# Reordering GpSimd work in the cross-attention loop and moving the first gather indices of the expert stage from ScalarE to GpSimd

A Trainium2 kernel in raw Bass, reviewed for correctness before it was run.

## The reference

~~~python
import numpy as np
import jax
import jax.numpy as jnp
def _softmax(x, axis=-1):
    return jax.nn.softmax(x, axis=axis)
def _gelu(x):
    return jax.nn.gelu(x, approximate=True)
def _silu(x):
    return jax.nn.silu(x)
def _sigmoid(x):
    return jax.nn.sigmoid(x)
def _layernorm(x, axis=-1, eps=1e-05):
    m = jnp.mean(x, axis=axis, keepdims=True)
    v = jnp.var(x, axis=axis, keepdims=True)
    return (x - m) / jnp.sqrt(v + eps)
def _scatter_add(tgt, idx, src, axis=0):
    return tgt.at[idx].add(src)
def _segment_sum(src, seg, n):
    return jax.ops.segment_sum(src, seg, n)
kernel_name = 'mk_decoder_preln_d1_seqx_r4_3c2e36'
def setup_inputs(seed: int=0):
    np.random.seed(seed)
    _w = jnp.asarray
    def _rec_inputs():
        import jax
        import jax.numpy as jnp
        _rk = jax.random.key(seed)
        x = -0.0005207 + 1.001 * jax.random.normal(jax.random.fold_in(_rk, 1), (8, 256, 512), jnp.float32)
        _lenS = 256 - jax.random.randint(jax.random.fold_in(_rk, 7), (8,), 0, max(1, 256 // 4) + 1, jnp.int32)
        _lenS2 = 256 - jax.random.randint(jax.random.fold_in(_rk, 8), (8,), 0, max(1, 256 // 4) + 1, jnp.int32)
        _ctx_2048P = jax.random.normal(jax.random.fold_in(_rk, 12), (8, 16, 512), jnp.float32)
        _ctx_2048c = jax.random.dirichlet(jax.random.fold_in(_rk, 512), 0.3 * jnp.ones((16,), jnp.float32), (8, 256))
        _ctx_2048t = jnp.einsum('bsk,bkd->bsd', _ctx_2048c, _ctx_2048P)
        _ctx_2048t = _ctx_2048t * jax.lax.rsqrt(jnp.mean(jnp.square(_ctx_2048t)) + 1e-12) * 0.953939
        ctx_2048 = -5.72187e-05 + 0.999849 * (_ctx_2048t + 0.3 * jax.random.normal(jax.random.fold_in(_rk, 612), (8, 256, 512), jnp.float32))
        _validS = jnp.arange(256)[None, :] < _lenS[:, None]
        _validS2 = jnp.arange(256)[None, :] < _lenS2[:, None]
        _causal = jnp.tril(jnp.ones((256, 256), dtype=bool))
        mask_BxSx4224_bf0 = jnp.logical_not(jnp.ones((8, 256, 1056), dtype=bool))
        return (x, ctx_2048, mask_BxSx4224_bf0)
    x, ctx_2048, mask_BxSx4224_bf0 = _rec_inputs()
    def _L0_attn_setup():
        import jax, jax.numpy as jnp
        import numpy as np
        HIDDEN = 512
        HEADS = 16
        HEAD_DIM = HIDDEN // HEADS
        NEG = -10000000000.0
        key = jax.random.key(seed)
        k1, k2, k3 = jax.random.split(key, 3)
        x = jax.random.normal(k1, (2, 512, HIDDEN), dtype=jnp.float32)
        w_qkv = jax.random.normal(k2, (HIDDEN, 3 * HIDDEN), dtype=jnp.float32) / np.sqrt(HIDDEN)
        w_out = jax.random.normal(k3, (HIDDEN, HIDDEN), dtype=jnp.float32) / np.sqrt(HIDDEN)
        return {'x': x, 'w_qkv': w_qkv, 'w_out': w_out}
    _L0_attn_all = _L0_attn_setup()
    _L0_attn_in = {k: v for k, v in _L0_attn_all.items() if k in ('w_qkv', 'w_out')}
    del _L0_attn_all
    def _L0_xattn_setup():
        import jax, jax.numpy as jnp
        import numpy as np
        import math
        DIM = 512
        B, Q_LEN, KV_LEN = (8, 128, 1024)
        key = jax.random.key(seed)
        ks = jax.random.split(key, 8)
        x = jax.random.normal(ks[0], (B, Q_LEN, DIM), dtype=jnp.float32)
        mask = jnp.zeros((B, Q_LEN, KV_LEN + Q_LEN), dtype=bool)
        k_cache = jax.random.normal(ks[1], (B, KV_LEN, DIM), dtype=jnp.float32)
        v_cache = jax.random.normal(ks[2], (B, KV_LEN, DIM), dtype=jnp.float32)
        scale = 1.0 / math.sqrt(DIM)
        wq = jax.random.normal(ks[3], (DIM, DIM), dtype=jnp.float32) * scale
        wk = jax.random.normal(ks[4], (DIM, DIM), dtype=jnp.float32) * scale
        wv = jax.random.normal(ks[5], (DIM, DIM), dtype=jnp.float32) * scale
        wo = jax.random.normal(ks[6], (DIM, DIM), dtype=jnp.float32) * scale
        return {'x': x, 'mask': mask, 'k_cache': k_cache, 'v_cache': v_cache, 'wq': wq, 'wk': wk, 'wv': wv, 'wo': wo}
    _L0_xattn_all = _L0_xattn_setup()
    _L0_xattn_in = {k: v for k, v in _L0_xattn_all.items() if k in ('wq', 'wk', 'wv', 'wo')}
    del _L0_xattn_all
    def _L0_ffn_setup():
        import jax, jax.numpy as jnp
        import numpy as np
        B, S, H, E = (4, 512, 512, 8)
        key = jax.random.key(seed)
        k_x, k_wg, k_w, k_b = jax.random.split(key, 4)
        x = jax.random.normal(k_x, (B, S, H), dtype=jnp.float32)
        wg = jax.random.normal(k_wg, (H, E), dtype=jnp.float32) * (1.0 / np.sqrt(H))
        W = jax.random.normal(k_w, (E, H, H), dtype=jnp.float32) * (1.0 / np.sqrt(H))
        b = jax.random.normal(k_b, (E, H), dtype=jnp.float32) * 0.01
        return {'x': x, 'wg': wg, 'W': W, 'b': b}
    _L0_ffn_all = _L0_ffn_setup()
    _L0_ffn_in = {k: v for k, v in _L0_ffn_all.items() if k in ('wg', 'W', 'b')}
    del _L0_ffn_all
    return {'x': x, 'ctx_2048': ctx_2048, 'mask_BxSx4224_bf0': mask_BxSx4224_bf0, 'L0_attn_w_qkv': _L0_attn_in['w_qkv'], 'L0_attn_w_out': _L0_attn_in['w_out'], 'L0_xattn_wq': _L0_xattn_in['wq'], 'L0_xattn_wk': _L0_xattn_in['wk'], 'L0_xattn_wv': _L0_xattn_in['wv'], 'L0_xattn_wo': _L0_xattn_in['wo'], 'L0_ffn_wg': _L0_ffn_in['wg'], 'L0_ffn_W': _L0_ffn_in['W'], 'L0_ffn_b': _L0_ffn_in['b']}
def reference(x, ctx_2048, mask_BxSx4224_bf0, L0_attn_w_qkv, L0_attn_w_out, L0_xattn_wq, L0_xattn_wk, L0_xattn_wv, L0_xattn_wo, L0_ffn_wg, L0_ffn_W, L0_ffn_b):
    import jax
    import jax.numpy as jnp
    def _L0_attn_ref(x, w_qkv, w_out):
        import jax, jax.numpy as jnp
        import numpy as np
        HIDDEN = 512
        HEADS = 16
        HEAD_DIM = HIDDEN // HEADS
        NEG = -10000000000.0
        b, s, _ = x.shape
        qkv = x @ w_qkv
        qkv = qkv.reshape(b, s, 3, HEADS, HEAD_DIM)
        q, k, v = (qkv[:, :, 0], qkv[:, :, 1], qkv[:, :, 2])
        scale = jnp.sqrt(jnp.float32(HEAD_DIM)).astype(x.dtype)
        q = q / scale
        scores = jnp.einsum('bqhd,bkhd->bhqk', q, k)
        causal_mask = jnp.arange(s)[:, None] >= jnp.arange(s)[None, :]
        scores = jnp.where(causal_mask[None, None], scores, NEG)
        attn = jax.nn.softmax(scores, axis=-1)
        out = jnp.einsum('bhqk,bkhd->bqhd', attn, v).reshape(b, s, HIDDEN)
        return out @ w_out
    def _L0_xattn_ref(x, mask, k_cache, v_cache, wq, wk, wv, wo):
        import jax, jax.numpy as jnp
        import numpy as np
        import math
        DIM = 512
        B, Q_LEN, KV_LEN = (8, 128, 1024)
        q = jnp.einsum('bsd,ed->bse', x, wq)
        k_new = jnp.einsum('bsd,ed->bse', x, wk)
        v_new = jnp.einsum('bsd,ed->bse', x, wv)
        k = jnp.concatenate([k_cache, k_new], axis=1)
        v = jnp.concatenate([v_cache, v_new], axis=1)
        scale = 1.0 / math.sqrt(q.shape[-1])
        scores = jnp.einsum('bqd,bkd->bqk', q, k) * scale
        attn = jax.nn.softmax(scores, axis=-1)
        out = jnp.einsum('bqk,bkd->bqd', attn, v)
        return jnp.einsum('bqd,ed->bqe', out, wo)
    def _L0_ffn_ref(x, wg, W, b):
        import jax, jax.numpy as jnp
        import numpy as np
        B, S, H, E = (4, 512, 512, 8)
        Bv, Sv, Hv = x.shape
        Ev = W.shape[0]
        xt = x.reshape(-1, Hv)
        logits = xt @ wg
        probs = jax.nn.softmax(logits, axis=-1)
        idx = jnp.argmax(probs, axis=-1)
        gate = jnp.take_along_axis(probs, idx[:, None], axis=1)
        onehot = jax.nn.one_hot(idx, Ev, dtype=x.dtype)
        expert_out = jnp.einsum('nh,eoh->neo', xt, W) + b[None, :, :]
        combine = onehot * gate
        out = jnp.einsum('ne,neo->no', combine, expert_out)
        return out.reshape(Bv, Sv, Hv)
    x = x + _L0_attn_ref(_layernorm(x, axis=-1), L0_attn_w_qkv, L0_attn_w_out)
    x = x + _L0_xattn_ref(_layernorm(x, axis=-1), mask_BxSx4224_bf0, ctx_2048, ctx_2048, L0_xattn_wq, L0_xattn_wk, L0_xattn_wv, L0_xattn_wo)
    x = x + _L0_ffn_ref(_layernorm(x, axis=-1), L0_ffn_wg, L0_ffn_W, L0_ffn_b)
    return x
_drawn_inputs = setup_inputs
def setup_inputs(seed=0):
    import zlib
    import numpy as np
    out = dict(_drawn_inputs(seed))
    spreads = {}
    factors = {'L0_ffn_b': 8.0}
    for name, (base, spread) in spreads.items():
        noise = np.random.default_rng([zlib.crc32(name.encode()), seed]).standard_normal(out[name].shape)
        drawn = base * np.exp(spread * noise) if base else spread * noise
        out[name] = jnp.asarray(drawn.astype(out[name].dtype))
    for name, factor in factors.items():
        out[name] = (out[name] * factor).astype(out[name].dtype)
    return out
~~~

## The kernel before

This version passed the check below.

Parts that the change does not touch are left out, as marked.

~~~python
from contextlib import ExitStack
import concourse.bass as bass
from concourse import mybir
F32 = mybir.dt.float32
F32R = mybir.dt.float32r
BF16 = mybir.dt.bfloat16
I32 = mybir.dt.int32
U32 = mybir.dt.uint32
ALU = mybir.AluOpType
ACT = mybir.ActivationFunctionType
AX = mybir.AxisListType
P = 128
B, S, D = 8, 256, 512
DC = D // P
TB = S // P
NT = B * TB
H, HD = 16, 32
HG = P // HD
G = H // HG
E = 8
STAGED = 3
EPS = 1e-5
NEG = -1e10
BIG = 3e38
# ... lines 25 to 38 left out
def self_attention(nc, ident, x, w_qkv, w_out, x1, xin, xr, x1_out, x1_last_out, x1_first_in, stage, stage_in, next_weights):
    scale = float(HD) ** -0.5
    GH = G // 2
    HEAD_IN = 16 * 3
    NPROB, NPT = 4, 4
    STRIP = 352
    V_AT = {0: 0, 3: 128, 1: 192, 2: 288}
    with ExitStack() as cx:
        sb = lambda n, s, d=F32: cx.enter_context(nc.sbuf_tensor(n, s, d))
        ps = lambda n, s: cx.enter_context(nc.psum_tensor(n, s, F32))
        sem = lambda n: cx.enter_context(nc.semaphore(n))
# ... lines 50 to 65 left out
        with ExitStack() as early:
            raw = early.enter_context(nc.sbuf_tensor("a_raw", [P, 4, DC, D], F32))
# ... lines 68 to 84 left out
        SLOTS = {0: ["q3"], 2: ["k3"], 4: ["w0"], 5: ["w1", "X0"], 6: ["X1"], 7: ["y0"], 8: ["y1"], 9: ["q0"], 10: ["k0"],
                 11: ["q1", "k1"], 12: ["u0"], 13: ["u1"], 14: ["q2"], 15: ["k2"]}
        OWN, LATE = ("q3", "k3", "w0", "w1"), ("y0", "y1")
        ORDER = [j for s in sorted(SLOTS) for j in SLOTS[s]]
        PROLOGUE = ["X0", "X1", "q0", "k0", "q1", "k1", "q2", "k2", "u0", "u1"]
        assert sorted(PROLOGUE) == sorted(j for j in ORDER if j not in OWN + LATE)
        JOBS, HI_JOBS = len(ORDER), len(ORDER) - len(LATE)
        assert JOBS % 2 == 0
        T_LAG, LO_LAG, RINV_LAG, AV_LAG, R_LAG, ON_LAG, OT_LAG = 2, 3, 3, 4, 5, 6, 7
        LO_JOB_LAG = 1
        EPILOGUE_SLOTS = 10
        SPLIT_AT = {"X0": 0, "q0": 1, "q2": 2}
# ... lines 97 to 246 left out
        CONSTS = 9
# ... lines 248 to 477 left out
class Routing:
    SLOTS_OF = B * S
    ROWS = E * SLOTS_OF + (E + 3) * P
    STEPS = 9
    def __init__(self, nc, cx):
        sb = lambda n, s, d=F32: cx.enter_context(nc.sbuf_tensor("r_" + n, s, d))
        sem = lambda n: cx.enter_context(nc.semaphore("r_" + n))
        self.table = nc.dram_tensor("slots", [self.ROWS, 2], I32).ap()
# ... lines 486 to 495 left out
        self.ranks_ps = cx.enter_context(nc.psum_tensor("r_ranks", [P, TB + 1, E], F32))
# ... lines 497 to 500 left out
    CONSTS = 8
# ... lines 502 to 572 left out
def cross_attention(nc, ident, routing, x1, x1_out, x1_last_out, x1_first_in, ctx, wv, wo, wg, x2n, x2n_out, xin, xr, x2_sb, xn3_sb, bias, bias_sb, bias_in, stage, stage_in, w, expert_in):
    scale = float(D) ** -0.5
    RING = 7
    KEYS = 2 * S
    KC = KEYS // P
    with ExitStack() as cx:
        sb = lambda n, s, d=F32: cx.enter_context(nc.sbuf_tensor("b_" + n, s, d))
        sem = lambda n: cx.enter_context(nc.semaphore("b_" + n))
# ... lines 581 to 598 left out
        ring = [cx.enter_context(nc.psum_tensor(f"b_bank{i}", [P, D], F32)) for i in range(RING)]
        w_in = stage_in + [sem("wo_in")]
        wg_in, x_in, xr_in, c_in = (sem(n) for n in ("wg_in", "x_in", "xr_in", "c_in"))
        x2_out, xn3_out = x2n_out
        consts, unused_done, init_in = sem("consts"), sem("unused_done"), sem("init_in")
        tick, tick_pool = sem("tick"), sem("tick_pool")
        ln_dve, ln_rstd, xn_ready = sem("ln_dve"), sem("ln_rstd"), sem("xn_ready")
        ln3_dve, ln3_rstd, xn3_ready = sem("ln3_dve"), sem("ln3_rstd"), sem("xn3_ready")
        job_done, job_hi, job_ev = sem("job_done"), sem("job_hi"), sem("job_ev")
        c_hi, c_split = sem("c_hi"), sem("c_split")
        max_done, mx_done, ex_done, rinv_done = sem("max_done"), sem("mx_done"), sem("ex_done"), sem("rinv_done")
        ORDER = ("X0 X1 s0 s1 C0 C1 q0 q1 p0 p1 q2 q3 o0 o1 o2 o3 k0 y0 y1 k1 k2 k3 v0 Y0 Y1 v1 l0 l1").split()
        FRONT = "XCqkv"
        LAST = [j for j in ORDER if j[0] not in FRONT]
        PROLOGUE = ("wq0 wq1 wq2 wq3 wk0 wk1 X0 X1 wk2 wk3 q0 q1 C0 C1 q2 q3 wv0 wv1 k0 k1 wv2 wv3 k2 k3 wo0 v0 wo1 v1 "
                    "wo2 wo3").split()
        ev_jobs = lambda js: [j for j in js if j[0] != "s"]
        hi_jobs = lambda js: [j for j in js if j[0] not in "syYl"]
        def order(n):
            return ORDER if not isinstance(n, int) or n < B - 1 else LAST
        def count(j, n, kind):
            if isinstance(n, int) and n < 0:
                return kind(PROLOGUE).index(j)
            return len(kind(PROLOGUE)) + n * len(kind(ORDER)) + kind(order(n)).index(j)
        done_at = lambda j, n: count(j, n, list) + 1
        ev_at = lambda j, n: count(j, n, ev_jobs) + 1
        hi_at = lambda j, n: count(j, n, hi_jobs) + 1
        def has_routing(n):
            return not isinstance(n, int) or n > 0
        def route_after(n):
            return "q3" if order(n) is ORDER else "p1"
        def bank(j, n):
            if isinstance(n, int) and n < 0:
                return ring[PROLOGUE.index(j) % RING]
            return ring[(len(PROLOGUE) + order(n).index(j)) % RING]
        assert len(ORDER) % RING == 0
        def parts_of(j, n):
            b, i = bank(j, n), int(j[-1])
            toks = slice(i * P, (i + 1) * P)
            chunked = b[:, :].rearrange("p (c n) -> p c n", c=DC)
            return {"w": lambda: (wt_hi[j[1]][:, i, :], wt_lo[j[1]][:, i, :], b[:, :]),
                    "X": lambda: (xt_hi[:, :, toks], xt_lo[:, :, toks], chunked),
                    "C": lambda: (kt_hi[:, :, toks], kt_lo[:, :, toks], chunked),
                    "q": lambda: (qt_hi[:, i, :], qt_lo[:, i, :], b[:, 0:S]),
                    "k": lambda: (kt_hi[:, i, S:], kt_lo[:, i, S:], b[:, 0:S]),
                    "v": lambda: (v_hi[:, TB + i, :], v_lo[:, TB + i, :], b[:, :]),
                    "p": lambda: (pt_hi[:, 2 * i:2 * i + 2, :], pt_lo[:, 2 * i:2 * i + 2, :],
                                  b[:, :].rearrange("p (c n) -> p c n", c=2)),
                    "o": lambda: (ot_hi[:, i, :], ot_lo[:, i, :], b[:, 0:S])}[j[0]]()
        block = cx.enter_context(nc.Block())
        @block.sync
        def _(sp):
            chunks = lambda t: t.rearrange("(c p) n -> p c n", p=P)
            sp.dma_start(cin[:], batch_rows(ctx, 0)).then_inc(c_in, 16)
            sp.wait_ge(unused_done, 2)
            sp.dma_start(routing.table.rearrange("(p k) c -> p k c", p=P), unused[:]).then_inc(init_in, 16)
            sp.dma_start(raw[2][:], chunks(wv)).then_inc(w_in[2], 16)
            sp.dma_start(raw[3], chunks(wo)).then_inc(w_in[3], 16)
            sp.wait_ge(x1_out, 16 * (B - 1))
            sp.wait_ge(x1_last_out, 16)
            sp.dma_start(xr[:], batch_rows(x1, 0)).then_inc(xr_in, 16)
            sp.dma_start(wg_sb[:], chunks(wg)).then_inc(wg_in, 16)
            sp.wait_ge(xn_ready, TB)
            sp.dma_start(xin[:], batch_rows(x1, 1)).then_inc(x_in, 16)
            sp.wait_ge(c_split, 1)
            sp.wait_ge(job_done, done_at("C1", -1))
            sp.dma_start(cin[:], batch_rows(ctx, 1)).then_inc(c_in, 16)
            for i, n in enumerate("qkv"):
                sp.wait_ge(job_done, done_at(f"w{n}3", -1))
                sp.dma_start(stage[i][:], w[i].rearrange("(c p) h -> p c h", p=P)).then_inc(expert_in[i], 16)
            sp.wait_ge(job_done, done_at("wo3", -1))
            sp.dma_start(bias_sb[:], bass.AP(tensor=bias.tensor, offset=bias.offset, ap=[[0, P], [1, E * D]]))\
                .then_inc(bias_in, 16)
            def batch(n, more, load):
                if load:
                    sp.wait_ge(xn_ready, (n + 2) * TB)
                    sp.dma_start(xin[:], batch_rows(x1, n + 2)).then_inc(x_in, 16)
                    sp.wait_ge(c_split, n + 2)
                    sp.wait_ge(job_done, done_at("C1", n))
                    sp.dma_start(cin[:], batch_rows(ctx, n + 2)).then_inc(c_in, 16)
                sp.wait_ge(job_ev, ev_at("y1", n))
                sp.dma_start(batch_rows(x2n[:, 0:D], n), x2_sb[:]).then_inc(x2_out, 16)
                if more:
                    sp.dma_start(xr[:], batch_rows(x1, n + 1)).then_inc(xr_in, 16)
                sp.wait_ge(xn3_ready, (n + 1) * TB)
                sp.dma_start(batch_rows(x2n[:, D:], n), xn3_sb[:]).then_inc(xn3_out, 16)
            batch(0, True, True)
            with sp.Fori(1, B - 2) as n:
                batch(n, True, True)
            batch(B - 2, True, False)
            batch(B - 1, False, False)
        @block.gpsimd
        def _(pool):
            nc.gpsimd.memset(expo[:], -0.5).then_inc(consts, 1)
            pool.wait_ge(consts, 1)
            def rstd_ln2(k):
                pool.wait_ge(ln_dve, k * 5 + 5)
                nc.gpsimd.tensor_tensor(rstd[:, 0, :], veps[:, 0, :], expo[:], ALU.pow).then_inc(ln_rstd, 1)
            def rstd_ln3(k):
                pool.wait_ge(ln3_dve, k * 5 + 5)
                nc.gpsimd.tensor_tensor(rstd[:, 1, :], veps[:, 1, :], expo[:], ALU.pow).then_inc(ln3_rstd, 1)
            nc.gpsimd.memset(unused[:], 0).then_inc(unused_done, 1)
            pool.wait_ge(unused_done, 1)
            nc.gpsimd.iota(unused[:, :, 0], pattern=[[1, Routing.ROWS // P]], base=B * S, channel_multiplier=Routing.ROWS // P)\
                .then_inc(unused_done, 1)
            rstd_ln2(0)
            routing.constants(nc, pool)
            rstd_ln2(1)
            rstd_ln3(0)
            rstd_ln2(2)
            pool.wait_ge(init_in, 16)
            with pool.Fori(1, B - 2) as n:
                rstd_ln3(n)
                routing.store_entries(nc, pool, tick_pool, n - 1, True)
                rstd_ln2(n + 2)
            rstd_ln3(B - 2)
            routing.store_entries(nc, pool, tick_pool, B - 3, True)
            routing.store_entries(nc, pool, tick_pool, B - 2, True)
            rstd_ln3(B - 1)
        @block.scalar
        def _(act):
            def hi_part(j, n):
                act.wait_ge(job_done, done_at(j, n))
                hi, _, src = parts_of(j, n)
                nc.scalar.copy(hi, src).then_inc(job_hi, 1)
            def ctx_hi(k):
                act.wait_ge(c_in, 16 * (k + 1))
                nc.scalar.copy(v_hi[:, 0:TB, :], cin[:]).then_inc(c_hi, 1)
            for j in PROLOGUE:
                hi_part(j, -1)
                if j == "C1":
                    ctx_hi(0)
            def batch(n):
                for j in order(n):
                    if j[0] == "s":
                        q = int(j[1])
                        act.wait_ge(mx_done, n * TB + q + 1)
                        nc.scalar.activation(prob[:, q, :], bank(j, n)[:, :], ACT.Exp, scale=scale,
                                             bias=nmax[:, q:q + 1], accum_out=rsum[:, q:q + 1]).then_inc(ex_done, 1)
                    if j in hi_jobs(order(n)):
                        hi_part(j, n)
                    if j == route_after(n) and has_routing(n):
                        routing.exponentials(nc, act, n - 1)
                    if j == "o3" and order(n) is ORDER:
                        ctx_hi(n + 1)
            batch(0)
            with act.Fori(1, B - 1) as n:
                batch(n)
            batch(B - 1)
        @block.tensor
        def _(pe):
            def wait_bank(j, n):
                if isinstance(n, int) and n < 0:
                    before, of = PROLOGUE.index(j) - RING, -1
                    if before < 0:
                        return
                    last = PROLOGUE[before]
                else:
                    before = order(n).index(j) - RING
                    if before >= 0:
                        last, of = order(n)[before], n
                    elif isinstance(n, int) and n == 0:
                        last, of = PROLOGUE[before], -1
                    else:
                        last, of = ORDER[before], n - 1
                if last[0] == "s":
                    pe.wait_ge(ex_done, of * TB + int(last[1]) + 1)
                else:
                    pe.wait_ge(job_ev, ev_at(last, of))
            def job(j, n):
                wait_bank(j, n)
                b, i = bank(j, n), int(j[-1])
                toks = slice(i * P, (i + 1) * P)
                rows = slice(i * P, (i + 1) * P)
                chunks = range(DC)
                if j[0] == "w":
                    if i == 0:
                        pe.wait_ge(w_in["qkvo".index(j[1])], 16)
                    for c in chunks:
                        m = nc.tensor.transpose(b[:, c * P:(c + 1) * P], raw["qkvo".index(j[1])][:, c, rows], ident[:])
                elif j[0] in "XCY":
                    if j == "X0":
                        pe.wait_ge(xn_ready, (n + 2) * TB)
                    if j == "C0":
                        pe.wait_ge(c_in, 16 * (n + 2))
                    if j[0] == "Y":
                        pe.wait_ge(xn3_ready, n * TB + i + 1)
                    src = {"X": xn, "C": cin, "Y": xn3_sb}[j[0]]
                    for c in chunks:
                        m = nc.tensor.transpose(b[:, c * P:(c + 1) * P], src[:, i, c * P:(c + 1) * P], ident[:])
                elif j[0] in "qk":
                    if j == "q0":
                        pe.wait_ge(job_ev, ev_at("X1", n))
                    if isinstance(n, int) and n < 0 and i == 0:
                        pe.wait_ge(job_ev, ev_at(f"w{j[0]}3", n))
                    m = three_pass(nc.tensor.matmul, b[:, 0:S],
                                   ([wt_hi[j[0]][:, c, rows] for c in chunks], [wt_lo[j[0]][:, c, rows] for c in chunks]),
                                   ([xt_hi[:, c, :] for c in chunks], [xt_lo[:, c, :] for c in chunks]))
                elif j[0] == "v":
                    if isinstance(n, int) and n < 0 and i == 0:
                        pe.wait_ge(job_ev, ev_at("wv3", n))
                    m = three_pass(nc.tensor.matmul, b[:, :],
                                   ([xt_hi[:, c, toks] for c in chunks], [xt_lo[:, c, toks] for c in chunks]),
                                   ([wt_hi["v"][:, c, :] for c in chunks], [wt_lo["v"][:, c, :] for c in chunks]))
                elif j[0] == "s":
                    if i == 0:
                        pe.wait_ge(job_ev, ev_at("k3", n - 1))
                    m = three_pass(nc.tensor.matmul, b[:, :],
                                   ([qt_hi[:, c, toks] for c in chunks], [qt_lo[:, c, toks] for c in chunks]),
                                   ([kt_hi[:, c, :] for c in chunks], [kt_lo[:, c, :] for c in chunks]))
                elif j[0] == "p":
                    pe.wait_ge(ex_done, (n + 1) * TB)
                    for k in range(2):
                        for q in range(TB):
                            m = nc.tensor.transpose(b[:, (k * TB + q) * P:(k * TB + q + 1) * P],
                                                    prob[:, q, (2 * i + k) * P:(2 * i + k + 1) * P], ident[:])
                elif j[0] == "o":
                    if i == 0:
                        pe.wait_ge(job_ev, ev_at("p1", n))
                        pe.wait_ge(c_split, n + 1)
                    keys = range(KC)
                    m = three_pass(nc.tensor.matmul, b[:, 0:S],
                                   ([v_hi[:, k, rows] for k in keys], [v_lo[:, k, rows] for k in keys]),
                                   ([pt_hi[:, k, :] for k in keys], [pt_lo[:, k, :] for k in keys]))
                elif j[0] == "y":
# ... lines 824 to 946 left out
def mixture_of_experts(nc, ident, routing, x2n, x2n_out, w, bias_sb, bias_in, out, stage, expert_in):
    N = B * S
    BLOCKS = NT + E - 1
    AHEAD = 4
    BEHIND = 5
    RX = 6
    FIRST = 5
    YB = 3
    RING = 7
    W_JOBS = E * DC
    assert (BLOCKS - FIRST) % RX == 0 and RX % YB == 0 and FIRST > YB and RX > BEHIND
    assert STAGED * DC * D == RX * 2 * D and RX % STAGED == 0
    assert E * Routing.SLOTS_OF + (BLOCKS + AHEAD - N // P) * P <= Routing.ROWS
    with ExitStack() as cx:
        sb = lambda n, s, d=F32: cx.enter_context(nc.sbuf_tensor("c_" + n, s, d))
        sem = lambda n: cx.enter_context(nc.semaphore("c_" + n))
        wt_hi, wt_lo = sb("wt_hi", [P, DC, E * D], F32R), sb("wt_lo", [P, DC, E * D], F32R)
        xt_hi, xt_lo = sb("xt_hi", [P, 2, D], F32R), sb("xt_lo", [P, 2, D], F32R)
        y_sb = sb("y_sb", [P, YB, D])
        upto = sb("upto", [P, E, E])
        full_i, full = sb("full_i", [P, NT], I32), sb("full", [P, NT])
        block_i, block_no = sb("block_i", [P, BLOCKS + AHEAD], I32), sb("block_no", [P, BLOCKS + AHEAD])
        first_i, first = sb("first_i", [P, E], I32), sb("first", [P, E])
        number = sb("number", [P, E])
        over, blocks = sb("over", [P, E, NT]), sb("blocks", [P, E])
        cum, end, skip = sb("cum", [P, E, E]), sb("end", [P, E]), sb("skip", [P, E])
        past, owner = sb("past", [P, BLOCKS + AHEAD, E]), sb("owner", [P, BLOCKS + AHEAD])
        owner_i = sb("owner_i", [P, BLOCKS + AHEAD], I32)
        at, at_sum, at_i = sb("at", [P, BLOCKS + AHEAD, E]), sb("at_sum", [P, BLOCKS + AHEAD]), sb("at_i", [P, BLOCKS + AHEAD], I32)
        tab = sb("tab", [P, BLOCKS + AHEAD, 2], I32)
        gather_no, scatter_no = sb("gather_no", [P, RX, 1], U32), sb("scatter_no", [P, RX, 1], U32)
        ring = [cx.enter_context(nc.psum_tensor(f"c_bank{i}", [P, D], F32)) for i in range(RING)]
        t_ps, y_ps = ring[0:2], ring[2:4]
        w_in = expert_in
        rows_in, out_done = [sem(f"rows_in{i}") for i in range(RX)], [sem(f"out_done{i}") for i in range(RX)]
        tab_in = [sem(f"tab_in{i}") for i in range(RX)]
        consts, route, at_done = sem("consts"), sem("route"), sem("at_done")
        owner_done, tick_pool, tick_act = sem("owner_done"), sem("tick_pool"), sem("tick_act")
        w_done, w_hi_done, w_split = sem("w_done"), sem("w_hi_done"), sem("w_split")
        gather_no_done, scatter_no_done = sem("gather_no_done"), sem("scatter_no_done")
        t_done, xt_hi_done, xt_done = sem("t_done"), sem("xt_hi_done"), sem("xt_done")
        y_done, bias_done, fin_done = sem("y_done"), sem("bias_done"), sem("fin_done")
        block = cx.enter_context(nc.Block())
        CONSTS = 9
        def rows(k, columns):
            place, part = divmod(k % RX, RX // STAGED)
            return stage[(E + place) % STAGED][:].rearrange("p c n -> p (c n)")[:, part * 2 * D + columns.start:part * 2 * D + columns.stop]
        def blocks_loop(engine, step):
            for k in range(FIRST):
                step(0, k)
            with engine.Fori(0, (BLOCKS - FIRST) // RX) as i:
                for k in range(FIRST, FIRST + RX):
                    step(i, k)
        def number_of(i, k):
            return i * RX + k
        def turn(i, k):
            return i + k // RX
        def column(t, i, k, c):
            return t[:, k, c:c + 1] if isinstance(i, int) else t[:, bass.ds(i * RX + k, 1), c]
        @block.sync
        def _(sp):
            for e in range(E):
                if e >= STAGED:
                    sp.wait_ge(w_done, (e - STAGED + 1) * DC)
                    sp.dma_start(stage[e % STAGED][:], w[e].rearrange("(c p) h -> p c h", p=P)).then_inc(w_in[e % STAGED], 16)
            sp.wait_ge(routing.entries_in, 16 * NT)
            sp.wait_ge(at_done, 1)
            def entries(i, k):
                m = number_of(i, k)
                if k >= RX:
                    sp.wait_ge(tab_in[k % RX], 16 * turn(i, k))
                row = sp.value_load(at_i[0:1, m:m + 1] if isinstance(m, int) else at_i[0:1, bass.ds(m, 1)],
                                    min_val=0, max_val=Routing.ROWS - P)
                place = tab[:, m, :] if isinstance(m, int) else tab[:, bass.ds(m, 1), :].rearrange("p o c -> p (o c)")
                sp.dma_start(place, routing.table[bass.ds(row, P), :]).then_inc(tab_in[k % RX], 16)
            alone = RX + (BLOCKS + AHEAD) % RX
            for k in range(alone):
                entries(0, k)
            with sp.Fori(0, (BLOCKS + AHEAD - alone) // RX) as i:
                for k in range(alone, alone + RX):
                    entries(i, k)
        @block.gpsimd
        def _(pool):
            nc.gpsimd.memset(upto[:], 1.0).then_inc(consts, 1)
            nc.gpsimd.iota(full_i[:], pattern=[[P, NT]], base=0, channel_multiplier=0).then_inc(consts, 1)
            nc.gpsimd.iota(block_i[:], pattern=[[1, BLOCKS + AHEAD]], base=0, channel_multiplier=0).then_inc(consts, 1)
            nc.gpsimd.iota(first_i[:], pattern=[[Routing.SLOTS_OF, E]], base=0, channel_multiplier=0).then_inc(consts, 1)
            pool.wait_ge(consts, 4)
            nc.gpsimd.affine_select(out=upto[:], in_=upto[:], compare_op=ALU.is_ge, fill=0.0, base=0,
                                    pattern=[[1, E], [-1, E]], channel_multiplier=0).then_inc(consts, 1)
            nc.gpsimd.tensor_copy(full[:], full_i[:]).then_inc(consts, 1)
            nc.gpsimd.tensor_copy(block_no[:], block_i[:]).then_inc(consts, 1)
            nc.gpsimd.tensor_copy(first[:], first_i[:]).then_inc(consts, 1)
            nc.gpsimd.memset(at[:], 0.0).then_inc(consts, 1)
            routing.store_entries(nc, pool, tick_pool, B - 1, False)
            for s in x2n_out:
                pool.wait_ge(s, 16 * B)
            def gather(i, k):
                m = number_of(i, k)
                if isinstance(i, int) and k < RX and k % (RX // STAGED) == 0:
                    pool.wait_ge(w_done, (E - STAGED + 1 + k // (RX // STAGED)) * DC)
                pool.wait_ge(gather_no_done, m + 1)
                pool.sem_inc(tick_pool, 1)
                pool.indirect_dma_start(rows(k, slice(0, 2 * D)), None, x2n,
                                        bass.IndirectOffsetOnAxis(ap=gather_no[:, k % RX, :], axis=0),
                                        bounds_check=N - 1, oob_is_err=False).then_inc(rows_in[k % RX], 16)
            def scatter(i, k):
                m = number_of(i, k)
                pool.wait_ge(fin_done, m + 1)
                pool.wait_ge(scatter_no_done, m + 1)
                pool.sem_inc(tick_pool, 1)
                pool.indirect_dma_start(out, bass.IndirectOffsetOnAxis(ap=scatter_no[:, k % RX, :], axis=0),
                                        y_sb[:, k % YB, :], None, bounds_check=N - 1, oob_is_err=False)\
                    .then_inc(out_done[k % RX], 16)
            def step(i, k):
                gather(i, k)
                if k >= BEHIND:
                    scatter(i, k - BEHIND)
            blocks_loop(pool, step)
            for m in range(BLOCKS - BEHIND, BLOCKS):
                scatter(0, m)
            for k in range(BLOCKS - RX, BLOCKS):
                pool.wait_ge(out_done[k % RX], 16 * (turn(0, k) + 1))
        @block.scalar
        def _(act):
            routing.exponentials(nc, act, B - 1)
            for e in range(E):
                for c in range(DC):
                    i = e * DC + c
                    act.wait_ge(w_done, i + 1)
                    nc.scalar.copy(wt_hi[:, c, e * D:(e + 1) * D], ring[i % RING][:, :]).then_inc(w_hi_done, 1)
            def gather_numbers(i, k):
                act.wait_ge(tab_in[k % RX], (turn(i, k) + 1) * 16)
                act.sem_inc(tick_act, 1)
                nc.scalar.copy(gather_no[:, k % RX, :], column(tab, i, k, 0)).then_inc(gather_no_done, 1)
            def scatter_numbers(i, k):
                nc.scalar.copy(scatter_no[:, k % RX, :], column(tab, i, k, 0)).then_inc(scatter_no_done, 1)
            for m in range(AHEAD):
                gather_numbers(0, m)
            def step(i, k):
                m = number_of(i, k)
                act.wait_ge(t_done, m + 1)
                nc.scalar.copy(xt_hi[:, k % 2, :], t_ps[k % 2][:, :]).then_inc(xt_hi_done, 1)
                gather_numbers(i, k + AHEAD)
                if k >= 1:
                    scatter_numbers(i, k - 1)
            blocks_loop(act, step)
            scatter_numbers(0, BLOCKS - 1)
        @block.tensor
        def _(pe):
            def w_job(i):
                e, c = divmod(i, DC)
                if c == 0:
                    pe.wait_ge(w_in[e % STAGED], 16 * (e // STAGED + 1))
                if i >= RING:
                    pe.wait_ge(w_split, i - RING + 1)
                for o in range(DC):
                    m = nc.tensor.transpose(ring[i % RING][:, o * P:(o + 1) * P],
                                            stage[e % STAGED][:, o, c * P:(c + 1) * P], ident[:])
                m.then_inc(w_done, 1)
            for i in range(DC):
                w_job(i)
            routing.count(nc, pe, B - 1)
            for i in range(DC, W_JOBS):
                w_job(i)
            pe.wait_ge(owner_done, 1)
            pe.wait_ge(w_split, W_JOBS)
            def transposes(i, k):
                m = number_of(i, k)
                pe.wait_ge(rows_in[k % RX], (turn(i, k) + 1) * 16)
                if k >= 2:
                    pe.wait_ge(xt_done, m - 1)
                for c in range(DC):
                    t = nc.tensor.transpose(t_ps[k % 2][:, c * P:(c + 1) * P],
                                            rows(k, slice(D + c * P, D + (c + 1) * P)), ident[:])
                t.then_inc(t_done, 1)
            def product(i, k):
                m = number_of(i, k)
                e = pe.value_load(owner_i[0:1, bass.ds(m, 1)] if not isinstance(m, int) else owner_i[0:1, m:m + 1],
                                  min_val=0, max_val=E - 1)
                pe.wait_ge(xt_done, m + 1)
                if k >= 2:
                    pe.wait_ge(bias_done, m - 1)
                y = three_pass(nc.tensor.matmul, y_ps[k % 2][:, :],
                               ([xt_hi[:, k % 2, c * P:(c + 1) * P] for c in range(DC)],
                                [xt_lo[:, k % 2, c * P:(c + 1) * P] for c in range(DC)]),
                               ([wt_hi[:, c, bass.ds(e * D, D)] for c in range(DC)],
                                [wt_lo[:, c, bass.ds(e * D, D)] for c in range(DC)]))
                y.then_inc(y_done, 1)
            def step(i, k):
                transposes(i, k)
                if k >= 1:
                    product(i, k - 1)
            blocks_loop(pe, step)
            product(0, BLOCKS - 1)
        @block.vector
        def _(dve):
            steps = [0]
            def then(instruction):
                steps[0] += 1
                instruction.then_inc(route, 1)
                dve.wait_ge(route, steps[0])
            routing.choose(nc, dve, B - 1)
            routing.place_tokens(nc, dve, B - 1)
            dve.wait_ge(consts, CONSTS)
            then(nc.vector.tensor_tensor(number[:], routing.next[:], first[:], ALU.subtract))
            then(nc.vector.tensor_tensor(over[:], free_ap(number[:], 0, [[1, E], [0, NT]]),
                                         free_ap(full[:], 0, [[0, E], [1, NT]]), ALU.is_gt))
            then(nc.vector.tensor_reduce(blocks[:], over[:], AX.X, ALU.add))
            nc.vector.tensor_scalar(skip[:], blocks[:], -float(P), float(Routing.SLOTS_OF), ALU.mult, ALU.add)\
                .then_inc(route, 1)
            steps[0] += 1
            then(nc.vector.tensor_tensor(cum[:], upto[:], free_ap(blocks[:], 0, [[0, E], [1, E]]), ALU.mult))
            then(nc.vector.tensor_reduce(end[:], cum[:], AX.X, ALU.add))
            then(nc.vector.tensor_tensor(past[:], free_ap(end[:], 0, [[0, BLOCKS + AHEAD], [1, E]]),
                                         free_ap(block_no[:], 0, [[1, BLOCKS + AHEAD], [0, E]]), ALU.is_le))
            then(nc.vector.tensor_tensor(at[:, :, 0:E - 1], past[:, :, 0:E - 1],
                                         free_ap(skip[:], 0, [[0, BLOCKS + AHEAD], [1, E - 1]]), ALU.mult))
            then(nc.vector.tensor_reduce(at_sum[:], at[:], AX.X, ALU.add))
            nc.vector.scalar_tensor_tensor(at_i[:], block_no[:], float(P), at_sum[:], ALU.mult, ALU.add).then_inc(at_done, 1)
            then(nc.vector.tensor_reduce(owner[:], past[:], AX.X, ALU.add))
            nc.vector.tensor_scalar(owner_i[:], owner[:], float(E - 1), None, ALU.min).then_inc(owner_done, 1)
            for i in range(W_JOBS):
                e, c = divmod(i, DC)
                dve.wait_ge(w_hi_done, i + 1)
                nc.vector.tensor_tensor(wt_lo[:, c, e * D:(e + 1) * D], ring[i % RING][:, :],
                                        wt_hi[:, c, e * D:(e + 1) * D].bitcast(F32), ALU.subtract).then_inc(w_split, 1)
            dve.wait_ge(owner_done, 1)
            dve.wait_ge(bias_in, 16)
            def finish(i, k):
                m = number_of(i, k)
                e = dve.value_load(owner_i[0:1, bass.ds(m, 1)] if not isinstance(m, int) else owner_i[0:1, m:m + 1],
                                   min_val=0, max_val=E - 1)
                if k >= YB:
                    dve.wait_ge(out_done[(k - YB) % RX], (turn(i, k - YB) + 1) * 16)
                dve.wait_ge(y_done, m + 1)
                nc.vector.tensor_tensor(y_sb[:, k % YB, :], y_ps[k % 2][:, :], bias_sb[:, bass.ds(e * D, D)], ALU.add)\
                    .then_inc(bias_done, 1)
                dve.wait_ge(bias_done, m + 1)
                gate = column(tab, i, k, 1).bitcast(F32)
                nc.vector.scalar_tensor_tensor(y_sb[:, k % YB, :], y_sb[:, k % YB, :], gate, rows(k, slice(0, D)),
                                               ALU.mult, ALU.add).then_inc(fin_done, 1)
            def step(i, k):
                m = number_of(i, k)
                dve.wait_ge(xt_hi_done, m + 1)
                nc.vector.tensor_tensor(xt_lo[:, k % 2, :], t_ps[k % 2][:, :], xt_hi[:, k % 2, :].bitcast(F32),
                                        ALU.subtract).then_inc(xt_done, 1)
                if k >= 1:
                    finish(i, k - 1)
            blocks_loop(dve, step)
            finish(0, BLOCKS - 1)
def program(nc, x, ctx, w_qkv, w_out, wq, wk, wv, wo, wg, w, bias, out):
    with ExitStack() as cx:
        ident = cx.enter_context(nc.sbuf_tensor("ident", [P, P], F32))
        x1 = nc.dram_tensor("x1", [B * S, D], F32).ap()
        x2n = nc.dram_tensor("x2n", [B * S, 2 * D], F32).ap()
        stage_tensor = lambda i: cx.enter_context(nc.sbuf_tensor(f"stage{i}", [P, DC, D], F32))
        stage = [stage_tensor(0), stage_tensor(1)]
        sem = lambda n: cx.enter_context(nc.semaphore(n))
        x1_out, x1_last_out, x2n_out = sem("x1_out"), sem("x1_last_out"), (sem("x2_out"), sem("xn3_out"))
        rows_tensor = lambda n: cx.enter_context(nc.sbuf_tensor(n, [P, TB, D], F32))
        xin, xr = rows_tensor("xin"), rows_tensor("xr")
        x1_first_in = sem("x1_first_in")
        stage_in = [cx.enter_context(nc.semaphore(f"stage_in{i}")) for i in range(STAGED)]
        expert_in = [cx.enter_context(nc.semaphore(f"expert_in{i}")) for i in range(STAGED)]
# ... lines 1212 to 1215 left out
        bias_sb, bias_in = cx.enter_context(nc.sbuf_tensor("bias_sb", [P, E * D], F32)), sem("bias_in")
# ... lines 1217 to 1220 left out
def kernel(x, ctx_2048, mask_BxSx4224_bf0, L0_attn_w_qkv, L0_attn_w_out, L0_xattn_wq, L0_xattn_wk, L0_xattn_wv,
# ... lines 1222 to 1231 left out
    args = [nc.dram_tensor(n, a.shape, mybir.dt.from_np(a.dtype), kind="ExternalInput").ap()
            for n, a in arrays.items()]
    out = nc.dram_tensor("result", [B * S, D], F32, kind="ExternalOutput").ap()
# ... lines 1235 to 1238 left out
~~~

## The change

In the cross-attention loop, GpSimd now computes the reciprocal standard deviation for batch n + 2 before it stores the routing entries of batch n - 1, so the next layer norm is not held behind the entry stores. In the expert stage, GpSimd makes the first `AHEAD` columns of gather indices itself from `tab`. The first row gathers then no longer wait for ScalarE to finish its 32 weight copies. ScalarE keeps producing the later indices, four blocks ahead, and `gather_no_done` keeps the same running count.

~~~diff
--- before.py
+++ after.py
@@ -708,10 +708,10 @@
             rstd_ln2(2)
             pool.wait_ge(init_in, 16)
             with pool.Fori(1, B - 2) as n:
                 rstd_ln3(n)
+                rstd_ln2(n + 2)
                 routing.store_entries(nc, pool, tick_pool, n - 1, True)
-                rstd_ln2(n + 2)
             rstd_ln3(B - 2)
             routing.store_entries(nc, pool, tick_pool, B - 3, True)
             routing.store_entries(nc, pool, tick_pool, B - 2, True)
             rstd_ln3(B - 1)
@@ -1061,8 +1061,11 @@
             def step(i, k):
                 gather(i, k)
                 if k >= BEHIND:
                     scatter(i, k - BEHIND)
+            for k in range(AHEAD):
+                pool.wait_ge(tab_in[k], 16)
+                nc.gpsimd.tensor_copy(gather_no[:, k, :], tab[:, k, 0:1]).then_inc(gather_no_done, 1)
             blocks_loop(pool, step)
             for m in range(BLOCKS - BEHIND, BLOCKS):
                 scatter(0, m)
             for k in range(BLOCKS - RX, BLOCKS):
@@ -1080,10 +1083,8 @@
                 act.sem_inc(tick_act, 1)
                 nc.scalar.copy(gather_no[:, k % RX, :], column(tab, i, k, 0)).then_inc(gather_no_done, 1)
             def scatter_numbers(i, k):
                 nc.scalar.copy(scatter_no[:, k % RX, :], column(tab, i, k, 0)).then_inc(scatter_no_done, 1)
-            for m in range(AHEAD):
-                gather_numbers(0, m)
             def step(i, k):
                 m = number_of(i, k)
                 act.wait_ge(t_done, m + 1)
                 nc.scalar.copy(xt_hi[:, k % 2, :], t_ps[k % 2][:, :]).then_inc(xt_hi_done, 1)
~~~

## The check

The check is the build for the chip, then a run in the instruction-level simulator with its race detector on. The run must end, and the outputs must be finite and agree with the reference within bounds. The ways it can end:

A. it passes
B. a data race: two accesses to the same memory (SBUF, PSUM or DRAM) that nothing orders, a PSUM bank conflict among them
C. a semaphore race: a wait that different increments can meet, or an increment or clear that is not ordered with a wait and can change what the wait sees
D. deadlock or hang: instructions wait on each other for ever, whether the build finds the cycle, the simulator stops, or the run times out
E. NaN or inf turns up in an output or on the way
F. wrong values: finite, but they differ from the reference by more than the check allows
G. a read of memory that was never written or still holds another tile's data, or an access out of bounds
H. the build refuses the kernel: no space, an operand or instruction that the hardware rules do not allow, or a check of the builder such as low-precision accumulation
I. the chip stops the program with an error

## The review, before the run

**Order in the attention loop.** `rstd_ln2(n + 2)` waits for `ln_dve` at `(n + 2) * 5 + 5`, the same value as before. It writes `rstd[:, 0, :]` behind the same wait. A deadlock needs VectorE to wait for the entries of batch n - 1 before it finishes those statistics. Reuse of the entry buffers belongs to the placement of batch n, one trip later, while `X0` of trip n + 1 already needs batch n + 2 normalised. The bodies of `store_entries` and the VectorE loop are not shown, so a small risk of a hang or of a lost implied order remains.

**Progress in the expert stage.** The new copies wait for `tab_in[0..3]`. Those loads need `entries_in` and `at_done`, which depend on GpSimd only through earlier instructions. ScalarE now goes straight to `t_done`, which needs gather 0, which needs copy 0. No cycle.

**Earlier gathers into `stage`.** Gather 0 can now start while weight evacuation still runs. `pool.wait_ge(w_done, (E - STAGED + 1 + k // (RX // STAGED)) * DC)` gives 24, 28 and 32 for k = 0, 2, 4. These are the last PE reads of stages 2, 0 and 1, the buffers `rows` names. Safe. PE writes `t_ps` only after `w_split` reaches 32.

**`tab` reads.** `scatter_numbers` on ScalarE has no wait of its own and used to lean on ScalarE's own first four waits. Now the order is GpSimd's wait for `tab_in[k]`, gather, `rows_in`, PE, `t_done`, ScalarE. At step (0, k + 1) that covers column k, since GpSimd itself has waited for `tab_in[k]` before the gather. Each block has its own column of `tab`, so no load overwrites one.

**Shapes and values.** `gather_no[:, k, :]` and `tab[:, k, 0:1]` are both [128, 1]. Indices stay below 20,000, so int32 to uint32 is exact. Neither operand is in PSUM.

**`gather_no` reuse.** ScalarE first rewrites slot 0 for block 6, after `t_done` reaches 3, by when gather 0 has landed. Safe provided each gather really observed its own copy.

**`gather_no_done`: least trusted.** It had one producer, ScalarE, whose increments arrive in order. Now GpSimd supplies increments 1 to 4 and ScalarE number 5 onward, and the waits remain `pool.wait_ge(gather_no_done, m + 1)`. The totals agree: 4 plus one per ScalarE step.

The question is whether ScalarE's first increment is ordered after all four from GpSimd. ScalarE makes block 4's index after `act.wait_ge(t_done, m + 1)` with m = 0. That leads back through PE and `rows_in[0]` to gather 0, and gather 0 waited only for `gather_no_done >= 1`. It therefore proves copy 0 complete and copies 1 to 3 merely issued.

Nothing waits for 4 before the first gather. Program order is not completion: this kernel waits on its own semaphores even within one engine, as in `pool.wait_ge(unused_done, 1)` between the memset and the iota.

By semaphore edges alone, the wait for 2 before gather 1 can be met by copies 0 and 1, or by copy 0 and ScalarE's block 4 copy. In the second case gather 1 would read a slot whose writer nothing has observed. The waits for 3 and 4 have the same ambiguity.

In real time the four copies finish long before a DMA, 32 weight jobs and a transpose, so values should be right. A detector that judges by ordering edges should still object. It would accept the code only if a DMA issue counts as proof that earlier GpSimd instructions completed. `pool.wait_ge(gather_no_done, AHEAD)` after the copies, or a separate semaphore for them, would close it.

**Numerics.** The arithmetic is unchanged.

Chances: A 37%, B 6%, C 46%, D 6%, E 1%, F 1%, G 1%, H 2%, I 0%.

Forecast: C

## The result

The version failed with a semaphore race.

~~~text
SemaphoreRace: Activation (I-5755) increments semaphore 215:c_gather_no_done from 4 to 5 and is not ordered after Pool (I-5529)'s wait for it >= 2, which can be met by Pool (I-5517) (incremented it to 2) and also by this update: on hardware the wait may pass after either.
~~~

## The repair

A later version passed the same check. Against the failing version:

~~~diff
--- before.py
+++ after.py
@@ -977,19 +977,19 @@
         gather_no, scatter_no = sb("gather_no", [P, RX, 1], U32), sb("scatter_no", [P, RX, 1], U32)
         ring = [cx.enter_context(nc.psum_tensor(f"c_bank{i}", [P, D], F32)) for i in range(RING)]
         t_ps, y_ps = ring[0:2], ring[2:4]
         w_in = expert_in
         rows_in, out_done = [sem(f"rows_in{i}") for i in range(RX)], [sem(f"out_done{i}") for i in range(RX)]
         tab_in = [sem(f"tab_in{i}") for i in range(RX)]
         consts, route, at_done = sem("consts"), sem("route"), sem("at_done")
         owner_done, tick_pool, tick_act = sem("owner_done"), sem("tick_pool"), sem("tick_act")
         w_done, w_hi_done, w_split = sem("w_done"), sem("w_hi_done"), sem("w_split")
-        gather_no_done, scatter_no_done = sem("gather_no_done"), sem("scatter_no_done")
+        gather_first_done, gather_no_done, scatter_no_done = sem("gather_first_done"), sem("gather_no_done"), sem("scatter_no_done")
         t_done, xt_hi_done, xt_done = sem("t_done"), sem("xt_hi_done"), sem("xt_done")
         y_done, bias_done, fin_done = sem("y_done"), sem("bias_done"), sem("fin_done")
         block = cx.enter_context(nc.Block())
         CONSTS = 9
         def rows(k, columns):
             place, part = divmod(k % RX, RX // STAGED)
             return stage[(E + place) % STAGED][:].rearrange("p c n -> p (c n)")[:, part * 2 * D + columns.start:part * 2 * D + columns.stop]
         def blocks_loop(engine, step):
             for k in range(FIRST):
@@ -1039,38 +1039,41 @@
             nc.gpsimd.tensor_copy(first[:], first_i[:]).then_inc(consts, 1)
             nc.gpsimd.memset(at[:], 0.0).then_inc(consts, 1)
             routing.store_entries(nc, pool, tick_pool, B - 1, False)
             for s in x2n_out:
                 pool.wait_ge(s, 16 * B)
             def gather(i, k):
                 m = number_of(i, k)
                 if isinstance(i, int) and k < RX and k % (RX // STAGED) == 0:
                     pool.wait_ge(w_done, (E - STAGED + 1 + k // (RX // STAGED)) * DC)
-                pool.wait_ge(gather_no_done, m + 1)
+                if isinstance(i, int) and k < AHEAD:
+                    pool.wait_ge(gather_first_done, k + 1)
+                else:
+                    pool.wait_ge(gather_no_done, m + 1 - AHEAD)
                 pool.sem_inc(tick_pool, 1)
                 pool.indirect_dma_start(rows(k, slice(0, 2 * D)), None, x2n,
                                         bass.IndirectOffsetOnAxis(ap=gather_no[:, k % RX, :], axis=0),
                                         bounds_check=N - 1, oob_is_err=False).then_inc(rows_in[k % RX], 16)
             def scatter(i, k):
                 m = number_of(i, k)
                 pool.wait_ge(fin_done, m + 1)
                 pool.wait_ge(scatter_no_done, m + 1)
                 pool.sem_inc(tick_pool, 1)
                 pool.indirect_dma_start(out, bass.IndirectOffsetOnAxis(ap=scatter_no[:, k % RX, :], axis=0),
                                         y_sb[:, k % YB, :], None, bounds_check=N - 1, oob_is_err=False)\
                     .then_inc(out_done[k % RX], 16)
             def step(i, k):
                 gather(i, k)
                 if k >= BEHIND:
                     scatter(i, k - BEHIND)
             for k in range(AHEAD):
                 pool.wait_ge(tab_in[k], 16)
-                nc.gpsimd.tensor_copy(gather_no[:, k, :], tab[:, k, 0:1]).then_inc(gather_no_done, 1)
+                nc.gpsimd.tensor_copy(gather_no[:, k, :], tab[:, k, 0:1]).then_inc(gather_first_done, 1)
             blocks_loop(pool, step)
             for m in range(BLOCKS - BEHIND, BLOCKS):
                 scatter(0, m)
             for k in range(BLOCKS - RX, BLOCKS):
                 pool.wait_ge(out_done[k % RX], 16 * (turn(0, k) + 1))
         @block.scalar
         def _(act):
             routing.exponentials(nc, act, B - 1)
             for e in range(E):
~~~

## Which parts matter

Each of these was run through the same check:

- only the part of the repair at lines 986 to 986 (from `gather_no_done, scatter_no_done = sem("gather_no_done"), sem("scatter_`) of the failing version: failed with a semaphore race, as before
- the repair without its part at lines 1048 to 1048 (from `pool.wait_ge(gather_no_done, m + 1)`) of the failing version: deadlocked ("DeadlockException: Deadlock detected! / simulate(): machine quiescent with 24 timeline(s) still parked — deadlock: /   core 0 I-5524: parked on SemWait { wait: SyncWait { sync_type: semaphore, id: 216, ant_name: Some("c_gather_no_done"), wait_mode: sem_ge_imm, wait_value: Some(1), wait_reg: None }, receive_overhead_ns: 8 }")
- the repair without its part at lines 1067 to 1067 (from `nc.gpsimd.tensor_copy(gather_no[:, k, :], tab[:, k, 0:1]).then_inc(gat`) of the failing version: deadlocked ("DeadlockException: Deadlock detected! / simulate(): machine quiescent with 24 timeline(s) still parked — deadlock: /   core 0 I-5524: parked on SemWait { wait: SyncWait { sync_type: semaphore, id: 215, ant_name: Some("c_gather_first_done"), wait_mode: sem_ge_imm, wait_value: Some(1), wait_reg: None }, receive_overhead_ns: 8 }")

## Why

**The fault.** One semaphore, `gather_no_done`, got two producers whose increments are not fully ordered with each other, while the waits still treat its value as one sequence. GpSimd makes the first four increments with `nc.gpsimd.tensor_copy(gather_no[:, k, :], tab[:, k, 0:1]).then_inc(gather_no_done, 1)`. ScalarE makes the rest in `gather_numbers`. Each gather still waits with `pool.wait_ge(gather_no_done, m + 1)`.

**The message, counted out.**
- A wait for 2 is `m + 1` with m = 1, so I-5529 is the wait of gather 1.
- The increment to 2 comes from the second GpSimd copy, k = 1, so I-5517 is that copy.
- The increment from 4 to 5 is ScalarE's first. With its prologue loop gone, that is `gather_numbers(i, k + AHEAD)` in step (0, 0), for block 4, so I-5755 is that copy.

**Why it is unordered.** Before its increment ScalarE waits for `t_done` to reach 1. That leads back through the transposes of block 0 and `rows_in[0]` to gather 0. Gather 0 had waited only for 1, and it stands in GpSimd's stream before the wait for 2. The chain therefore places ScalarE's increment after the wait for 1 and says nothing about the wait for 2. Copy 0 plus ScalarE's block 4 copy also make 2, and then gather 1 would read `gather_no[:, 1, :]` without having observed copy 1.

In the version before, ScalarE alone incremented this semaphore, so value m + 1 meant copy m.

**What removes it.** The repair gives GpSimd's four copies their own semaphore, `gather_first_done`. Gathers 0 to 3 wait there for `k + 1`. The other gathers wait for `m + 1 - AHEAD` on `gather_no_done`, which only ScalarE now increments. For block 4 that is 1, which is ScalarE's first copy, and each later step adds one. This is a cure: each gather again waits for the copy of its own index.

**The runs of parts.**
- Line 986 alone, which adds the semaphore, still fails with a semaphore race.
- Without the new waits at line 1048 the kernel deadlocks. GpSimd's wait for `gather_no_done >= 1` stands before gather 0. ScalarE's first increment stands after its wait for `t_done`, which needs gather 0. GpSimd waits for ScalarE, and ScalarE waits for GpSimd.
- Without the new increment at line 1067, gather 0 waits for `gather_first_done >= 1`, which nothing raises.

In this repair the move of the increments and the move of the waits are therefore both needed, and the declaration only gives them a name.

**What has nothing to do with it.** The repair leaves the earlier `rstd_ln2(n + 2)` as the change wrote it, and keeps the first four copies on GpSimd with their `tab_in` waits. The passing run covers both. Moving the work was sound; sharing the counter was not.

**Not settled.** The tool named only the wait for 2. The waits for 3 and 4 look exposed in the same way, but no message shows it. A wait for all four on the shared semaphore before the first gather was not run.

## On a chip

The ambiguity is real in the code: if the wait passed on ScalarE's increment, gather 1 could use indices not yet written and fetch wrong rows, or skip rows through `oob_is_err=False`. "GPSIMD Engine Reference" in the Trainium skill says consecutive Pool instructions are not a barrier between its cores, so issue of gather 0 does not prove copy 1 complete. It would nevertheless need a tiny copy to outlast a whole gather, whatever weight jobs were left and a transpose, so harm is unlikely; nothing was run on a chip.

## The review in hindsight

The review named the right letter, semaphore and pair of events. The deciding step was following ScalarE's first increment backwards to gather 0 and stopping at the wait that gather had really made: "It therefore proves copy 0 complete and copies 1 to 3 merely issued." From that it derived the alternative the tool later printed: "the wait for 2 before gather 1 can be met by copies 0 and 1, or by copy 0 and ScalarE's block 4 copy."

It also did not let the matching totals, four plus one per ScalarE step, settle the matter.

One claim in the proposed fixes was not tested. It says that `pool.wait_ge(gather_no_done, AHEAD)` "would close it". That wait can be met only by the four GpSimd copies, because ScalarE cannot increment before gather 0. So it would prove all four copies complete, and the later wait for 2 would find the count already at 4. That wait would stay in the code, however, with ScalarE's increment still not ordered after it. Whether the detector treats such a wait as already satisfied was not checked and is not shown. Its other suggestion, a separate semaphore, is the repair that passed, though it did not say that the remaining waits must then drop by `AHEAD`. The run without the whole edit of the waits deadlocks, already at gather 0's wait for 1; leaving out only the drop was not run.

## What to carry to other kernels

When part of a counted sequence moves to another engine, check every wait on that counter, not just the final total. For each wait, ask whether the other producer's increments that are meant to come later, which may be the old producer's as here, are ordered after the wait itself; if they are ordered only after an earlier wait, the value may no longer name one event. Giving each producer its own semaphore restored the meaning here, but increments and waits must move together, as the two deadlocked partial repairs show, and the offsets must be recounted.
